# A change to a kernel

A Trainium2 kernel in Tile for eight cores. Each change is traced through the code before it is run; then its result is given, and at the end why.

## The inputs

The reference program's inputs, by name, type and shape, before any split over the cores:

~~~text
x: bfloat16 [8, 256, 48, 48]
L0_conv_W: bfloat16 [512, 256]
L0_conv_bias: bfloat16 [512]
L1_conv_norm_w: bfloat16 [2, 256]
L1_conv_norm_b: bfloat16 [2, 256]
L1_conv_in_proj_w: bfloat16 [2, 1024, 256]
L1_conv_conv_w: bfloat16 [2, 512, 4]
L1_conv_conv_b: bfloat16 [2, 512]
L1_conv_x_proj_w: bfloat16 [2, 48, 512]
L1_conv_dt_proj_w: bfloat16 [2, 512, 16]
L1_conv_dt_proj_b: bfloat16 [2, 512]
L1_conv_A_log: bfloat16 [2, 512, 16]
L1_conv_D_param: bfloat16 [2, 512]
L1_conv_out_proj_w: bfloat16 [2, 256, 512]
~~~

## The kernel

This version passes the check below.

~~~python
from concourse import mybir
import concourse.bass as bass
F32 = mybir.dt.float32
BF16 = mybir.dt.bfloat16
F16 = mybir.dt.float16
ACT = mybir.ActivationFunctionType
ALU = mybir.AluOpType
L = 2304
NB = 18
C = 256
DI = 512
NS = 16
CHUNKS = [(0, 384), (384, 896), (896, 1408), (1408, 1920), (1920, 2304)]
SG = 4
def input_shard_spec():
    return {"x": (("core_a", "core_b", "hbm"), None, None, None)}
def kernel(tc, ins, outs):
    nc = tc.nc
    with tc.sbuf_pool(name="const", bufs=1) as const, tc.tile_pool(
        name="dram", bufs=1, space=bass.MemoryType.DRAM
    ) as dram:
        with tc.block(schedule_with_timeline_sim=True):
            _body(tc, nc, ins, outs, const, dram)
def _body(tc, nc, ins, outs, const, dram):
    V, S, G, T = nc.vector, nc.scalar, nc.gpsimd, nc.tensor
    ident = const.tile([128, 128], BF16, name="ident")
    ident16 = const.tile([128, 128], F16, name="ident16")
    for t in (ident, ident16):
        G.memset(t[:], 1.0)
        G.affine_select(out=t[:], in_=t[:], pattern=[[-1, 128]], compare_op=ALU.is_equal,
                        fill=0.0, base=0, channel_multiplier=1)
    cen = const.tile([128, 2, 256], BF16, name="cen")
    G.memset(cen[:], -1.0 / 256)
    for a in range(2):
        G.affine_select(out=cen[:, a, a * 128:a * 128 + 128], in_=cen[:, a, a * 128:a * 128 + 128],
                        pattern=[[-1, 128]], compare_op=ALU.not_equal, fill=255.0 / 256, base=0,
                        channel_multiplier=1)
    gmat = const.tile([128, 128], F32, name="gmat")
    G.memset(gmat[:], 0.125)
    gv = gmat[:].rearrange("p (g j) -> p g j", j=8)
    G.affine_select(out=gv, in_=gv, pattern=[[-8, 16], [0, 8]], compare_op=ALU.is_ge,
                    fill=0.0, base=0, channel_multiplier=1)
    G.affine_select(out=gv, in_=gv, pattern=[[8, 16], [0, 8]], compare_op=ALU.is_ge,
                    fill=0.0, base=7, channel_multiplier=-1)
    ones = const.tile([1, 128], BF16, name="ones")
    V.memset(ones[:], 1.0)
    onec = const.tile([128, 1], BF16, name="onec")
    V.memset(onec[:], 1.0)
    onef = const.tile([128, 1], F32, name="onef")
    V.memset(onef[:], 1.0)
    onesq = const.tile([128, 128], BF16, name="onesq")
    V.memset(onesq[:], 1.0)
    eps5 = const.tile([128, 1], F32, name="eps5")
    V.memset(eps5[:], 1e-5)
    warm = const.tile([128, 1], F32, name="warm")
    S.activation(out=warm[:], in_=eps5[:], func=ACT.Ln)
    tid = const.tile([1, NB], F32, name="tid")
    for nt in range(NB):
        V.memset(tid[:, nt:nt + 1], 32.0 + nt)
    m102 = const.tile([1, 1], F32, name="m102")
    V.memset(m102[:], -1.02)
    mone = const.tile([128, 1], F32, name="mone")
    V.memset(mone[:], -1.0)
    mhalf = const.tile([128, 8], F32, name="mhalf")
    V.memset(mhalf[:], -0.5)
    x1 = const.tile([128, 2, L], F32, name="x1")
    bst1 = const.tile([128, 2, 9, 6], F32, name="bst1")
    gsc = const.tile([128, 2, 2, 2], F32, name="gsc")
    def gn_coeffs(bst, stage, wk, pp):
        mv = wk.tile([128, 2, 3], F32, name="mv", tag="mv")
        for a in range(2):
            V.bn_aggr(out=mv[:, a, 0:2], in_=bst[:, a, :, :].rearrange("p n s -> p (n s)"))
        V.tensor_tensor(out=mv[:, :, 2], in0=mv[:, :, 0], in1=mv[:, :, 0], op=ALU.mult)
        pg = pp.tile([128, 6], F32, name="pg", tag="tr", bufs=2)
        T.matmul(out=pg[:], lhsT=gmat[:], rhs=mv[:].rearrange("p a s -> p (a s)"), start=True, stop=True)
        gm = wk.tile([128, 2, 3], F32, name="gm", tag="gm")
        V.tensor_copy(out=gm[:].rearrange("p a s -> p (a s)"), in_=pg[:])
        var = wk.tile([128, 2, 2], F32, name="var", tag="var")
        V.scalar_tensor_tensor(out=var[:, :, 0], in0=gm[:, :, 1], scalar=1e-5, in1=gm[:, :, 2], op0=ALU.add, op1=ALU.add)
        V.tensor_tensor(out=var[:, :, 1], in0=gm[:, :, 0], in1=gm[:, :, 0], op=ALU.mult)
        V.tensor_tensor(out=var[:, :, 0], in0=var[:, :, 0], in1=var[:, :, 1], op=ALU.subtract)
        G.tensor_tensor(out=gsc[:, stage, :, 0], in0=var[:, :, 0], in1=mhalf[:, 0:2], op=ALU.pow)
        V.scalar_tensor_tensor(out=gsc[:, stage, :, 1], in0=gm[:, :, 0], scalar=-1.0, in1=gsc[:, stage, :, 0],
                               op0=ALU.mult, op1=ALU.mult)
    dds = [dram.tile([4, 128 * 2049], BF16, name=f"dd{q}") for q in range(2)]
    Wt = []
    with tc.sbuf_pool(name="s0", bufs=1) as p0, tc.psum_pool(name="ps0", bufs=1) as pp0:
        x_sb = p0.tile([128, 2, L], BF16, name="x_sb")
        xin = ins["x"][0].rearrange("c h w -> c (h w)").rearrange("(a p) t -> p a t", p=128)
        for a in range(2):
            (nc.sync if a == 0 else nc.scalar).dma_start(out=x_sb[:, a, :], in_=xin[:, a, :])
        wn = p0.tile([128, 4, 256], BF16, name="wn")
        nc.sync.dma_start(out=wn[:], in_=ins["L0_conv_W"].rearrange("(a p) c -> p a c", p=128))
        wb = p0.tile([1, 512], BF16, name="wb")
        nc.sync.dma_start(out=wb[:], in_=ins["L0_conv_bias"].rearrange("(a f) -> a f", a=1))
        bpb = p0.tile([128, 2], BF16, name="bpb")
        nc.scalar.dma_start(out=bpb[:], in_=ins["L0_conv_bias"][256:512].rearrange("(a p) -> p a", p=128))
        bp = p0.tile([128, 2], F32, name="bp")
        G.tensor_copy(out=bp[:], in_=bpb[:])
        wT = p0.tile([128, 2, 512], BF16, name="wT")
        for h in range(2):
            pt = pp0.tile([128, 512], BF16, name="pt", tag="tr", bufs=2)
            for a in range(4):
                T.transpose(out=pt[:, a * 128:(a + 1) * 128], in_=wn[:, a, h * 128:(h + 1) * 128], identity=ident[:])
            V.tensor_copy(out=wT[:, h, :], in_=pt[:])
        bst0 = p0.tile([128, 2, 6, 6], F32, name="bst0")
        for a in range(2):
            for j in range(6):
                V.bn_stats(out=bst0[:, a, j, :], in_=x_sb[:, a, j * 384:(j + 1) * 384])
        gn_coeffs(bst0, 0, p0, pp0)
        xg = p0.tile([128, 2, L], F16, name="xg")
        for a in range(2):
            V.tensor_scalar(out=xg[:, a, :], in0=x_sb[:, a, :], scalar1=gsc[:, 0, a, 0:1],
                            scalar2=gsc[:, 0, a, 1:2], op0=ALU.mult, op1=ALU.add)
        feat = p0.tile([128, NB, 256], BF16, name="feat")
        phT = p0.tile([128, 2, L], F16, name="phT")
        CH = [(j * 512, min(512, L - j * 512)) for j in range(5)]
        pos = x1
        rn = p0.tile([128, L], F32, name="rn", tag="E", bufs=3)
        for t0, w in CH:
            sq = p0.tile([128, 2, 512], BF16, name="sq", tag="sq", bufs=2)
            for a in range(2):
                pf = pp0.tile([128, 512], F32, name="pf", tag="S", bufs=5)
                for h in range(2):
                    T.matmul(out=pf[:, :w], lhsT=wT[:, h, 256 + a * 128:384 + a * 128], rhs=xg[:, h, t0:t0 + w],
                             start=(h == 0), stop=(h == 1))
                S.activation(out=sq[:, a, :w], in_=pf[:, :w], func=ACT.Square, bias=bp[:, a:a + 1])
                V.tensor_scalar(out=pos[:, a, t0:t0 + w], in0=pf[:, :w], scalar1=bp[:, a:a + 1], scalar2=None,
                                op0=ALU.add)
            pq = pp0.tile([128, 512], F32, name="pq", tag="tr", bufs=2)
            for a in range(2):
                T.matmul(out=pq[:, :w], lhsT=onesq[:], rhs=sq[:, a, :w], start=(a == 0), stop=(a == 1))
            V.tensor_scalar(out=rn[:, t0:t0 + w], in0=pq[:, :w], scalar1=1e-24, scalar2=None, op0=ALU.max)
        S.activation(out=rn[:], in_=rn[:], func=ACT.Ln)
        for t0, w in CH:
            S.activation(out=rn[:, t0:t0 + w], in_=rn[:, t0:t0 + w], func=ACT.Exp, scale=-0.5)
            for a in range(2):
                V.tensor_tensor(out=phT[:, a, t0:t0 + w], in0=pos[:, a, t0:t0 + w], in1=rn[:, t0:t0 + w], op=ALU.mult)
        late0 = p0.tile([128, 1], F32, name="late0")
        V.tensor_scalar(out=late0[:], in0=rn[:, 0:1], scalar1=0.0, scalar2=None, op0=ALU.mult)
        def features():
            for b2 in range(NB // 2):
                pf = pp0.tile([128, 2, 256], F32, name="pff", tag="tr", bufs=2)
                for b in range(2):
                    tb = b2 * 2 + b
                    for h in range(2):
                        T.matmul(out=pf[:, b, :], lhsT=xg[:, h, tb * 128:(tb + 1) * 128], rhs=wT[:, h, 0:256],
                                 start=(h == 0), stop=False)
                    T.matmul(out=pf[:, b, :], lhsT=ones[:], rhs=wb[:, 0:256], start=False, stop=True)
                S.copy(out=feat[:, b2 * 2:b2 * 2 + 2, :], in_=pf[:])
                yield
        def weights():
          for l in range(2):
            d = {}
            wl = p0.tile([128, 8, 256], BF16, name=f"wl{l}", tag="wl")
            nc.sync.dma_start(out=wl[:], in_=ins["L1_conv_in_proj_w"][l].rearrange("(a p) c -> p a c", p=128))
            cw = p0.tile([128, 4, 4], BF16, name="cw", tag="cw")
            nc.sync.dma_start(out=cw[:], in_=ins["L1_conv_conv_w"][l].rearrange("(a p) k -> p a k", p=128))
            cwf = p0.tile([128, 4, 4], F32, name="cwf", tag="cwf")
            G.tensor_copy(out=cwf[:], in_=cw[:])
            d["wc"] = const.tile([128, 2, 4, 512], BF16, name=f"wc{l}")
            d["wz"] = const.tile([128, 2, 512], BF16, name=f"wz{l}")
            for k in range(4):
                wk_ = p0.tile([128, 4, 256], BF16, name="wk", tag="wk", bufs=2)
                for i in range(4):
                    G.tensor_scalar(out=wk_[:, i, :], in0=wl[:, i, :], scalar1=cwf[:, i, k:k + 1], scalar2=1.0,
                                    op0=ALU.mult, op1=ALU.mult)
                for h in range(2):
                    pt = pp0.tile([128, 512], BF16, name="pt", tag="tr", bufs=2)
                    for i in range(4):
                        T.transpose(out=pt[:, i * 128:(i + 1) * 128], in_=wk_[:, i, h * 128:(h + 1) * 128],
                                    identity=ident[:])
                    S.copy(out=d["wc"][:, h, k, :], in_=pt[:])
                    yield
            for h in range(2):
                pt = pp0.tile([128, 512], BF16, name="pt", tag="tr", bufs=2)
                for i in range(4):
                    T.transpose(out=pt[:, i * 128:(i + 1) * 128], in_=wl[:, 4 + i, h * 128:(h + 1) * 128],
                                identity=ident[:])
                S.copy(out=d["wz"][:, h, :], in_=pt[:])
                yield
            ow = p0.tile([128, 2, 512], BF16, name="ow", tag="ow")
            nc.sync.dma_start(out=ow[:], in_=ins["L1_conv_out_proj_w"][l].rearrange("(a p) d -> p a d", p=128))
            d["ow"] = const.tile([128, 4, 256], BF16, name=f"owT{l}")
            for a in range(2):
                pt = pp0.tile([128, 512], F32, name="pt", tag="tr", bufs=2)
                for i in range(4):
                    src = [(a, ident[:])] if l else [(e, cen[:, e, a * 128:(a + 1) * 128]) for e in range(2)]
                    for k, (e, m) in enumerate(src):
                        T.matmul(out=pt[:, i * 128:(i + 1) * 128], lhsT=ow[:, e, i * 128:(i + 1) * 128], rhs=m,
                                 start=(k == 0), stop=(k == len(src) - 1))
                S.copy(out=d["ow"][:, :, a * 128:(a + 1) * 128], in_=pt[:].rearrange("p (i c) -> p i c", i=4))
                yield
            xp = p0.tile([48, 512], BF16, name="xp", tag="xp")
            nc.sync.dma_start(out=xp[:], in_=ins["L1_conv_x_proj_w"][l])
            d["xp"] = const.tile([128, 4, 48], BF16, name=f"xpT{l}")
            pt = pp0.tile([128, 4, 48], BF16, name="pt", tag="tr", bufs=2)
            for i in range(4):
                T.transpose(out=pt[:, i, :], in_=xp[:, i * 128:(i + 1) * 128], identity=ident[:48, :48])
            S.copy(out=d["xp"][:], in_=pt[:])
            yield
            dtn = p0.tile([128, 4, 16], BF16, name="dtn", tag="dtn")
            nc.sync.dma_start(out=dtn[:], in_=ins["L1_conv_dt_proj_w"][l].rearrange("(a p) r -> p a r", p=128))
            d["dtw"] = const.tile([16, 512], BF16, name=f"dtT{l}")
            pt = pp0.tile([16, 512], BF16, name="pt", tag="tr", bufs=2)
            for i in range(4):
                T.transpose(out=pt[:, i * 128:(i + 1) * 128], in_=dtn[:, i, :], identity=ident[:])
            S.copy(out=d["dtw"][:], in_=pt[:])
            yield
            al = p0.tile([128, 4, 16], BF16, name="al", tag="al")
            nc.sync.dma_start(out=al[:], in_=ins["L1_conv_A_log"][l].rearrange("(a p) s -> p a s", p=128))
            d["A"] = const.tile([128, 4, 16], F32, name=f"A{l}")
            S.activation(out=d["A"][:], in_=al[:], func=ACT.Exp, bias=late0[:])
            G.tensor_scalar(out=d["A"][:], in0=d["A"][:], scalar1=-1.0, scalar2=None, op0=ALU.mult)
            vec = p0.tile([128, 16], BF16, name="vec", tag="vec")
            for j, (nm, n) in enumerate((("conv_b", 4), ("dt_proj_b", 4), ("D_param", 4), ("norm_w", 2), ("norm_b", 2))):
                off = [0, 4, 8, 12, 14][j]
                nc.sync.dma_start(out=vec[:, off:off + n],
                                  in_=ins["L1_conv_" + nm][l].rearrange("(a p) -> p a", p=128))
            d["vec"] = const.tile([128, 16], F32, name=f"vec{l}")
            G.tensor_copy(out=d["vec"][:], in_=vec[:])
            d["dD"] = const.tile([128, 4, 128], BF16, name=f"dD{l}")
            for i in range(4):
                G.tensor_scalar(out=d["dD"][:, i, :], in0=ident[:], scalar1=d["vec"][:, 8 + i:9 + i], scalar2=1.0,
                                op0=ALU.mult, op1=ALU.mult)
            d["xn"] = const.tile([128, 2, L + 3], BF16, name=f"xn{l}")
            G.memset(d["xn"][:, :, 0:3], 0.0)
            d["hl"] = const.tile([128, 4, 16], F32, name=f"hl{l}")
            Wt.append(d)
            yield
        NG = 2
        W = NG * 128
        fl = p0.tile([1, NB], F32, name="fl")
        PTs = {}
        live = {}
        def av(ng, part=None):
            PT = PTs[ng]
            lo, hi = (0, W) if part is None else (part * 128, part * 128 + 128)
            n0 = ng * W + lo
            w = hi - lo
            po = pp0.tile([128, 2, W], F32, name="po", tag="av", bufs=1)
            for a in range(2):
                for mb in range(NB):
                    T.matmul(out=po[:, a, :w], lhsT=feat[:, mb, a * 128:(a + 1) * 128], rhs=PT[:, mb, lo:hi],
                             start=(mb == 0), stop=(mb == NB - 1))
            V.tensor_tensor(out=x1[:, :, n0:n0 + w], in0=po[:, :, :w], in1=x_sb[:, :, n0:n0 + w], op=ALU.add)
            if part != 0:
                for a in range(2):
                    V.bn_stats(out=bst1[:, a, ng, :], in_=x1[:, a, ng * W:(ng + 1) * W])
        def sums(ng):
            PT = PTs[ng]
            pt1 = pp0.tile([1, W], F32, name="pt1", tag="tr", bufs=2)
            for mb in range(NB):
                T.matmul(out=pt1[:], lhsT=onec[:], rhs=PT[:, mb, :], start=(mb == 0), stop=(mb == NB - 1))
            jk = p0.tile([1, W], F32, name="jk", tag="jk", bufs=2)
            for b in range(NG):
                sl = slice(b * 128, b * 128 + 128)
                S.activation(out=jk[:, sl], in_=pt1[:, sl], func=ACT.Relu, bias=m102[:],
                             accum_out=fl[:, ng * NG + b:ng * NG + b + 1])
        def to_PT(nt, P, rs, into=None):
            ng, b = divmod(nt, NG)
            if into is None and b == 0:
                PTs[ng] = p0.tile([128, NB, W], BF16, name="PT", tag="PT", bufs=3)
            rs_ = p0.tile([128, 1], F32, name="rs_", tag="rs_", bufs=2)
            G.tensor_tensor(out=rs_[:], in0=rs, in1=mone[:], op=ALU.pow)
            dg = p0.tile([128, 128], BF16, name="dg", tag="dg", bufs=2)
            G.tensor_scalar(out=dg[:], in0=ident[:], scalar1=rs_[:], scalar2=1.0, op0=ALU.mult, op1=ALU.mult)
            for mg in range(5):
                k = min(4, NB - mg * 4)
                pt = pp0.tile([128, 512], F32, name="ptm", tag="tr", bufs=2)
                for q in range(k):
                    mb = mg * 4 + q
                    T.matmul(out=pt[:, q * 128:(q + 1) * 128], lhsT=P[:, mb * 128:(mb + 1) * 128],
                             rhs=dg[:], start=True, stop=True)
                ev = V.tensor_copy if nt >= NB - 1 and mg % 2 else S.copy
                PT, c0 = into or (PTs[ng], b * 128)
                ev(out=PT[:, mg * 4:mg * 4 + k, c0:c0 + 128],
                   in_=pt[:, :k * 128].rearrange("p (q n) -> p q n", q=k))
        def sim(nt, j, tok=None):
            tok = slice(nt * 128, (nt + 1) * 128) if tok is None else tok
            w = min(512, L - j * 512)
            ps = pp0.tile([128, 512], F32, name="ps", tag="S", bufs=5)
            for h in range(2):
                T.matmul(out=ps[:, :w], lhsT=phT[:, h, tok],
                         rhs=phT[:, h, j * 512:j * 512 + w], start=(h == 0), stop=(h == 1))
            return ps, w
        def softmax16(m16):
            nb_ = p0.tile([128, 1], F32, name="nb", tag="nb", bufs=3)
            e16 = p0.tile([128, 16], F32, name="e16", tag="e16", bufs=3)
            sm = p0.tile([128, 1], F32, name="sm", tag="sm", bufs=3)
            V.tensor_scalar(out=nb_[:], in0=m16[:, 0:1], scalar1=-1.0, scalar2=None, op0=ALU.mult)
            S.activation(out=e16[:], in_=m16[:], func=ACT.Exp, bias=nb_[:], accum_out=sm[:])
            return nb_, e16, sm
        def front(nt):
            cand = p0.tile([128, NB, 8], F32, name="cand", tag="cand", bufs=2)
            cf = cand[:].rearrange("p c e -> p (c e)")
            banks = []
            for j in range(5):
                ps, w = sim(nt, j)
                banks.append((ps, w))
                nc_ = w // 128
                pv = ps[:, :w].rearrange("p (k c) -> p c k", c=nc_)
                for c in range(nc_):
                    V.max(out=cand[:, j * 4 + c, :], in_=pv[:, c, :])
            m16 = p0.tile([128, 16], F32, name="m16", tag="m16", bufs=3)
            V.max(out=m16[:, 0:8], in_=cf)
            c2 = p0.tile([128, NB * 8], F32, name="c2", tag="c2", bufs=1)
            V.match_replace(out=c2[:], in_to_replace=m16[:, 0:8], in_values=cf, imm_value=-1e30)
            V.max(out=m16[:, 8:16], in_=c2[:])
            nb_, e16, sm = softmax16(m16)
            E = p0.tile([128, L], F32, name="E", tag="E", bufs=3)
            for j, (ps, w) in enumerate(banks):
                S.activation(out=E[:, j * 512:j * 512 + w], in_=ps[:, :w], func=ACT.Exp, bias=nb_[:])
            live[nt] = (E, e16, sm)
        def back(nt):
            E, e16, sm = live.pop(nt)
            P = p0.tile([128, L], BF16, name="P", tag="P", bufs=2)
            if nt < NB - 2:
                M = p0.tile([128, L], BF16, name="M", tag="M", bufs=2)
                V.tensor_scalar(out=M[:], in0=E[:], scalar1=e16[:, 15:16], scalar2=None, op0=ALU.is_ge)
                G.tensor_tensor(out=P[:], in0=E[:], in1=M[:], op=ALU.mult)
            else:
                ac = p0.tile([128, 5], F32, name="ac", tag="ac", bufs=2)
                for j in range(5):
                    sl = slice(j * 512, min(L, j * 512 + 512))
                    V.scalar_tensor_tensor(out=P[:, sl], in0=E[:, sl], scalar=e16[:, 15:16], in1=E[:, sl],
                                           op0=ALU.is_ge, op1=ALU.mult, accum_out=ac[:, j:j + 1])
            to_PT(nt, P, sm[:])
            if nt >= NB - 2:
                r1 = p0.tile([128, 1], F32, name="r1", tag="r1", bufs=2)
                V.tensor_reduce(out=r1[:], in_=ac[:], axis=mybir.AxisListType.X, op=ALU.add)
                V.scalar_tensor_tensor(out=r1[:], in0=sm[:], scalar=-1.02, in1=r1[:], op0=ALU.mult, op1=ALU.add)
                V.tensor_scalar(out=flt[:, nt - NB + 2:nt - NB + 3], in0=r1[:], scalar1=0.0, scalar2=None, op0=ALU.max)
        zero = p0.tile([128, 2049], BF16, name="zero", tag="sq", bufs=2)
        G.memset(zero[:], 0.0)
        for q in range(2):
            for b in range(4):
                nc.sync.dma_start(out=dds[q][b, :].rearrange("(k x) -> k x", x=2049), in_=zero[:])
        wgen = weights()
        fgen = features()
        flt = p0.tile([128, 2], F32, name="flt")
        for nt in range(NB):
            front(nt)
            for _ in range(5 if nt else 1):
                next(fgen, None)
            if nt == NB - 1:
                av(NB // NG - 2)
                sums(NB // NG - 2)
            if nt >= 1:
                back(nt - 1)
            if nt >= 3 and (nt - 3) % NG == NG - 1:
                av((nt - 3) // NG)
                sums((nt - 3) // NG)
            if nt >= 2:
                for _ in range(2):
                    next(wgen, None)
        for _ in wgen:
            pass
        av(NB // NG - 1, 0)
        back(NB - 1)
        av(NB // NG - 1, 1)
        pz = pp0.tile([1, 2], F32, name="pz", tag="tr", bufs=2)
        T.matmul(out=pz[:], lhsT=onef[:], rhs=flt[:], start=True, stop=True)
        V.tensor_copy(out=fl[:, NB - 2:NB], in_=pz[:])
        V.tensor_scalar(out=fl[:], in0=fl[:], scalar1=0.0, scalar2=None, op0=ALU.is_gt)
        V.tensor_tensor(out=fl[:], in0=fl[:], in1=tid[:], op=ALU.mult)
        flm = p0.tile([1, 1], F32, name="flm")
        V.tensor_reduce(out=flm[:], in_=fl[:], axis=mybir.AxisListType.X, op=ALU.add)
        fli = p0.tile([1, 1], mybir.dt.int32, name="fli")
        V.tensor_copy(out=fli[:], in_=flm[:])
        flag = nc.values_load(fli[:], min_val=0, max_val=NB * 32 + NB * NB)
        def exact(tile_id):
            tok = bass.ds(tile_id * 128, 128)
            PT = p0.tile([128, NB, W], BF16, name="PT", tag="PT", bufs=3)
            Ss = p0.tile([128, L], F32, name="Ss", tag="E", bufs=3)
            cand = p0.tile([128, 5, 8], F32, name="cand5", tag="cand", bufs=2)
            for j in range(5):
                ps, w = sim(0, j, tok)
                V.max(out=cand[:, j, :], in_=ps[:, :w])
                S.copy(out=Ss[:, j * 512:j * 512 + w], in_=ps[:, :w])
            m16 = p0.tile([128, 16], F32, name="m16", tag="m16", bufs=3)
            V.max(out=m16[:, 0:8], in_=cand[:].rearrange("p c e -> p (c e)"))
            S2 = p0.tile([128, L], F32, name="S2", tag="E", bufs=3)
            V.match_replace(out=S2[:], in_to_replace=m16[:, 0:8], in_values=Ss[:], imm_value=-1e30)
            V.max(out=m16[:, 8:16], in_=S2[:])
            nb_, e16, sm = softmax16(m16)
            E = p0.tile([128, L], BF16, name="Eb", tag="M", bufs=2)
            S.activation(out=E[:], in_=Ss[:], func=ACT.Exp, bias=nb_[:])
            V.match_replace(out=S2[:], in_to_replace=m16[:, 8:16], in_values=S2[:], imm_value=-1e30)
            P = p0.tile([128, L], BF16, name="P", tag="P", bufs=2)
            for j in range(5):
                sl = slice(j * 512, min(L, j * 512 + 512))
                V.scalar_tensor_tensor(out=P[:, sl], in0=S2[:, sl], scalar=-1e29, in1=E[:, sl],
                                       op0=ALU.is_le, op1=ALU.mult)
            to_PT(0, P, sm[:], (PT, 0))
            po = pp0.tile([128, 2, W], F32, name="po", tag="av", bufs=1)
            for a in range(2):
                for mb in range(NB):
                    T.matmul(out=po[:, a, :128], lhsT=feat[:, mb, a * 128:(a + 1) * 128],
                             rhs=PT[:, mb, 0:128], start=(mb == 0), stop=(mb == NB - 1))
            V.tensor_tensor(out=x1[:, :, tok], in0=po[:, :, :128], in1=x_sb[:, :, tok], op=ALU.add)
            ng = tile_id // NG
            for a in range(2):
                V.bn_stats(out=bst1[:, a, bass.ds(ng, 1), :], in_=x1[:, a, bass.ds(ng * W, W)])
        with tc.If(flag != 0):
            with tc.If(flag < 64) as one:
                exact(nc.s_assert_within(
                    flag - 32, 0, NB - 1,
                    skip_runtime_bounds_check_because="32 <= flag < 32 + NB when one tile is flagged"))
            with one.Else():
                with tc.For_i(0, NB, 1) as each:
                    exact(each)
        gn_coeffs(bst1, 1, p0, pp0)
    with tc.sbuf_pool(name="s1", bufs=1) as p1, tc.psum_pool(name="ps1", bufs=1) as pp1:
        ygs = {}
        fr = {}
        def frontend(l, ci):
            d = Wt[l]
            t0, t1 = CHUNKS[ci]
            n = t1 - t0
            nb = n // 128
            first = l == 0 and ci == 0
            f = fr[(l, ci)] = dict(n=n, nb=nb, Cb=[], dB=[])
            rstd = p1.tile([128, 4, 2], F32, name="rstd", tag="rstd", bufs=2)
            jk2 = p1.tile([128, 256], BF16, name="jk2", tag="jk2", bufs=1)
            xnT = p1.tile([128, 4, 256], BF16, name="xnT", tag="xnT", bufs=1)
            if l == 0:
                xg1 = p1.tile([128, 2, 512], BF16, name="xg1", tag="xg1", bufs=1)
                for a in range(2):
                    S.activation(out=xg1[:, a, :n], in_=x1[:, a, t0:t1], func=ACT.Identity,
                                 scale=gsc[:, 1, a, 0:1], bias=gsc[:, 1, a, 1:2])
            srcs = []
            for b in range(nb):
                if b % 2 == 0:
                    src2 = pp1.tile([128, 2, 256], F32, name="src", tag="misc", bufs=2)
                src = src2[:, b % 2, :]
                srcs.append(src)
                if l == 0:
                    for a in range(2):
                        T.matmul(out=src, lhsT=xg1[:, a, b * 128:(b + 1) * 128], rhs=cen[:, a, :],
                                 start=(a == 0), stop=(a == 1))
                else:
                    yg = ygs[(0, ci)]
                    for i in range(4):
                        T.matmul(out=src, lhsT=yg[:, i, b * 128:(b + 1) * 128], rhs=Wt[0]["ow"][:, i, :],
                                 start=(i == 0), stop=(i == 3))
            yield
            for b in range(nb):
                S.activation(out=jk2[:], in_=srcs[b], func=ACT.Square, accum_out=rstd[:, b, 1:2])
            G.tensor_scalar(out=rstd[:, :nb, 1], in0=rstd[:, :nb, 1], scalar1=1.0 / 256, scalar2=1e-5,
                            op0=ALU.mult, op1=ALU.add)
            G.tensor_tensor(out=rstd[:, :nb, 0], in0=rstd[:, :nb, 1], in1=mhalf[:, 0:nb], op=ALU.pow)
            yield
            for b in range(nb):
                S.activation(out=xnT[:, b, :], in_=srcs[b], func=ACT.Copy, scale=rstd[:, b, 0:1])
            for a in range(2):
                pt = pp1.tile([128, 512], BF16, name="ptx", tag="misc", bufs=2)
                for b in range(nb):
                    T.transpose(out=pt[:, b * 128:(b + 1) * 128], in_=xnT[:, b, a * 128:(a + 1) * 128],
                                identity=ident[:])
                S.activation(out=d["xn"][:, a, 3 + t0:3 + t1], in_=pt[:, :n], func=ACT.Identity,
                             scale=d["vec"][:, 12 + a:13 + a], bias=d["vec"][:, 14 + a:15 + a])
            yield
            v = p1.tile([128, 4, 512], BF16, name="v", tag="v", bufs=1)
            xz = p1.tile([128, 8, 512], BF16, name="xz", tag="xz", bufs=2)
            xc = f["xc"] = xz[:, 0:4, :]
            zs = f["zs"] = xz[:, 4:8, :]
            for i in range(4):
                pc = pp1.tile([128, 512], F32, name="pc", tag="misc", bufs=2)
                m = 0
                for k in range(4):
                    for h in range(2):
                        T.matmul(out=pc[:, :n], lhsT=d["wc"][:, h, k, i * 128:(i + 1) * 128],
                                 rhs=d["xn"][:, h, t0 + k:t1 + k], start=(m == 0), stop=(m == 7))
                        m += 1
                if first and i % 2:
                    V.tensor_scalar(out=v[:, i, :n], in0=pc[:, :n], scalar1=d["vec"][:, i:i + 1], scalar2=None,
                                    op0=ALU.add)
                else:
                    S.activation(out=v[:, i, :n], in_=pc[:, :n], func=ACT.Identity, bias=d["vec"][:, i:i + 1])
                yield
            def zmm(i):
                pc = pp1.tile([128, 512], F32, name="pz", tag="misc", bufs=2)
                for h in range(2):
                    T.matmul(out=pc[:, :n], lhsT=d["wz"][:, h, i * 128:(i + 1) * 128],
                             rhs=d["xn"][:, h, 3 + t0:3 + t1], start=(h == 0), stop=(h == 1))
                return pc
            pz = [zmm(0), zmm(1)]
            S.activation(out=xc[:, :, :n], in_=v[:, :, :n], func=ACT.Silu)
            for i in range(4):
                S.activation(out=zs[:, i, :n], in_=pz[i][:, :n], func=ACT.Silu)
                if i < 2:
                    pz.append(zmm(i + 2))
            yield
            px = pp1.tile([48, 512], F32, name="px", tag="misc", bufs=2)
            for i in range(4):
                T.matmul(out=px[:, :n], lhsT=d["xp"][:, i, :], rhs=xc[:, i, :n], start=(i == 0), stop=(i == 3))
            xd = p1.tile([48, 512], BF16, name="xd", tag="xd", bufs=2)
            S.copy(out=xd[:, :n], in_=px[:, :n])
            cd = dram.tile([16, n], BF16, name=f"cd{l}_{ci}")
            nc.sync.dma_start(out=cd[:], in_=xd[32:48, :n])
            BT = p1.tile([128, 4, 16], BF16, name="BT", tag="BT", bufs=2)
            pb = pp1.tile([128, 4, 16], F32, name="pb", tag="misc", bufs=2)
            for b in range(nb):
                for i in range(4):
                    T.matmul(out=pb[:, b, :], lhsT=xc[:, i, b * 128:(b + 1) * 128], rhs=d["xp"][:, i, 16:32],
                             start=(i == 0), stop=(i == 3))
            S.copy(out=BT[:, :nb, :], in_=pb[:, :nb, :])
            if not first:
                dflat = dds[(ci + l) % 2]
                for b in range(nb):
                    nc.sync.dma_start(out=dflat[b, :].rearrange("(k x) -> k x", x=2049)[:, 0:2048:128], in_=BT[:, b, :])
                dd = dflat[:, 0:128 * 2048].rearrange("b (k x) -> k b x", x=2048)
            dt = f["dt"] = p1.tile([128, 4, 512], BF16, name="dt", tag="dt", bufs=2)
            for i in range(4):
                pd = pp1.tile([128, 512], F32, name="pd", tag="misc", bufs=2)
                T.matmul(out=pd[:, :n], lhsT=d["dtw"][:, i * 128:(i + 1) * 128], rhs=xd[0:16, :n],
                         start=True, stop=True)
                S.activation(out=dt[:, i, :n], in_=pd[:, :n], func=ACT.Softplus, bias=d["vec"][:, 4 + i:5 + i])
            yield
            for sg in range(NS // SG):
                cb = p1.tile([128, SG, 512], BF16, name="cb", tag="cb", bufs=5)
                nc.sync.dma_start(
                    out=cb[:, :, :n],
                    in_=cd[sg * SG:(sg + 1) * SG, :].rearrange("(o s) t -> o s t", o=1).to_broadcast([128, SG, n]))
                f["Cb"].append(cb)
                db = p1.tile([128, 4, SG, 128], BF16, name="db", tag="db", bufs=6)
                if first:
                    for b in range(nb):
                        G.affine_select(
                            out=db[:, b, :, :],
                            in_=BT[:, b, sg * SG:(sg + 1) * SG].unsqueeze(2).to_broadcast([128, SG, 128]),
                            pattern=[[0, SG], [1, 128]], compare_op=ALU.is_equal, fill=0.0, base=0,
                            channel_multiplier=-1)
                else:
                    nc.sync.dma_start(out=db[:, :nb, :, :],
                                      in_=dd[:, 0:nb, 0:2048].rearrange("k b (s t) -> k b s t", t=128)
                                      [:, :, sg * SG:(sg + 1) * SG, :])
                f["dB"].append(db)
            yield
            uT = f["uT"] = p1.tile([128, 4, 512], BF16, name="uT", tag="uT", bufs=2)
            u = p1.tile([128, 4, 512], BF16, name="u", tag="v", bufs=1)
            V.tensor_tensor(out=u[:, :, :n], in0=dt[:, :, :n], in1=xc[:, :, :n], op=ALU.mult)
            for b in range(nb):
                pt = pp1.tile([128, 512], BF16, name="ptu", tag="misc", bufs=2)
                for i in range(4):
                    T.transpose(out=pt[:, i * 128:(i + 1) * 128], in_=u[:, i, b * 128:(b + 1) * 128],
                                identity=ident[:])
                (V.tensor_copy if first else S.copy)(out=uT[:, b, :], in_=pt[:])
        def exps(l, ci, step):
            d = Wt[l]
            f = fr[(l, ci)]
            n = f["n"]
            i, sg = divmod(step, NS // SG)
            if step == 0:
                f["a"] = {}
                if ci:
                    ae = p1.tile([128, 4, 16], F32, name="ae", tag="ae", bufs=2)
                    G.tensor_tensor(out=ae[:], in0=d["A"][:], in1=f["dt"][:, :, 0:1].to_broadcast([128, 4, 16]),
                                    op=ALU.mult)
                    S.activation(out=ae[:], in_=ae[:], func=ACT.Exp)
                    f["ah"] = p1.tile([128, 4, 16], BF16, name="ah", tag="ah", bufs=2)
                    f["ae"] = ae
            if sg == 0 and ci:
                G.tensor_tensor(out=f["ah"][:, i, :], in0=f["ae"][:, i, :], in1=d["hl"][:, i, :], op=ALU.mult)
            for q in range(SG):
                s = sg * SG + q
                a_ = p1.tile([128, 512], BF16, name="a_", tag="a", bufs=10)
                S.activation(out=a_[:, :n], in_=f["dt"][:, i, :n], func=ACT.Exp, scale=d["A"][:, i, s:s + 1])
                f["a"][(i, s)] = a_
        def inputs_(l, ci, step):
            f = fr[(l, ci)]
            i, sg = divmod(step, NS // SG)
            f["b"] = []
            for q in range(SG):
                s = sg * SG + q
                b_ = pp1.tile([128, 512], F32, name="b_", tag="b", bufs=4)
                for b in range(f["nb"]):
                    T.matmul(out=b_[:, b * 128:(b + 1) * 128], lhsT=f["uT"][:, b, i * 128:(i + 1) * 128],
                             rhs=f["dB"][sg][:, b, q, :], start=True, stop=(b > 0 or ci == 0))
                    if b == 0 and ci:
                        T.matmul(out=b_[:, 0:1], lhsT=ident[:], rhs=f["ah"][:, i, s:s + 1], start=False, stop=True)
                f["b"].append(b_)
        def scan(l, ci, step):
            d = Wt[l]
            f = fr[(l, ci)]
            n = f["n"]
            i, sg = divmod(step, NS // SG)
            if step == 0:
                ygs[(l, ci)] = p1.tile([128, 4, 512], BF16, name="yg", tag="yg", bufs=2)
            h = p1.tile([128, SG, 512], BF16, name="h", tag="h", bufs=3)
            ch = f["ch"] = p1.tile([128, SG, 512], BF16, name="ch", tag="ch", bufs=2)
            for q in range(SG):
                V.tensor_tensor_scan(out=h[:, q, :n], data0=f["a"].pop((i, sg * SG + q))[:, :n],
                                     data1=f["b"][q][:, :n], initial=0.0, op0=ALU.mult, op1=ALU.add)
            if ci < len(CHUNKS) - 1:
                G.tensor_copy(out=d["hl"][:, i, sg * SG:(sg + 1) * SG], in_=h[:, :, n - 1])
            G.tensor_tensor(out=ch[:, :, :n], in0=h[:, :, :n], in1=f["Cb"][sg][:, :, :n], op=ALU.mult)
        def outs_(l, ci, step):
            d = Wt[l]
            f = fr[(l, ci)]
            n = f["n"]
            i, sg = divmod(step, NS // SG)
            if sg == 0:
                f["y"] = pp1.tile([128, 512], F32, name="y", tag="y", bufs=2)
                T.matmul(out=f["y"][:, :n], lhsT=d["dD"][:, i, :], rhs=f["xc"][:, i, :n], start=True, stop=False)
            for q in range(SG):
                T.matmul(out=f["y"][:, :n], lhsT=ident[:], rhs=f["ch"][:, q, :n], start=False,
                         stop=(sg == NS // SG - 1 and q == SG - 1))
            if sg == NS // SG - 1:
                def gate(y=f["y"]):
                    V.tensor_tensor(out=ygs[(l, ci)][:, i, :n], in0=y[:, :n], in1=f["zs"][:, i, :n], op=ALU.mult)
                return gate
        nC = len(CHUNKS)
        evs = [dram.tile([8, 128, 2 * (t1 - t0)], BF16, name=f"every{c}") for c, (t0, t1) in enumerate(CHUNKS)]
        seq = [(0, 0), (0, 1)]
        for ci in range(2, nC):
            seq += [(1, ci - 2), (0, ci)]
        seq += [(1, nC - 2), (1, nC - 1)]
        for _ in frontend(0, 0):
            pass
        with tc.collective(replica_groups=[list(range(8))], shared_outs=[e[:] for e in evs], sems=nC) as cc:
            def project(ci):
                t0, t1 = CHUNKS[ci]
                n = t1 - t0
                pos_ = []
                for a in range(2):
                    po = pp1.tile([128, 512], F32, name="pof", tag="misc", bufs=2)
                    for i in range(4):
                        T.matmul(out=po[:, :n], lhsT=Wt[1]["ow"][:, i, a * 128:(a + 1) * 128],
                                 rhs=ygs[(1, ci)][:, i, :n], start=(i == 0), stop=(i == 3))
                    pos_.append(po)
                return pos_
            def finish(ci, pos_):
                t0, t1 = CHUNKS[ci]
                n = t1 - t0
                fin = p1.tile([128, 2 * n], BF16, name=f"fin{ci}", tag="fin", bufs=2)
                for a in range(2):
                    V.tensor_tensor(out=fin[:, a * n:(a + 1) * n], in0=pos_[a][:, :n], in1=x1[:, a, t0:t1], op=ALU.add)
                inc = cc.remote_dma_broadcast_einops(evs[ci][:], fin[:], remote_sem=cc.sems[ci],
                                                     repeat="R p f -> S R p f")
                cc.wait_inc(cc.sems[ci], inc, acquire=[evs[ci][:]])
                for r in range(8):
                    o = outs[0][r].rearrange("c h w -> c (h w)").rearrange("(a p) t -> p a t", p=128)
                    nc.sync.dma_start(out=o[:, :, t0:t1], in_=evs[ci][r].rearrange("p (a t) -> p a t", a=2))
            steps = [(l, ci, st) for l, ci in seq for st in range(16)]
            exps(*steps[0])
            inputs_(*steps[0])
            exps(*steps[1])
            due = {}
            nG = len(steps)
            gen = None
            with tc.manual_schedule(engines={mybir.EngineType.DVE, mybir.EngineType.Activation}):
                for g in range(nG + 4):
                    live_ = g < nG
                    if live_:
                        l, ci, st = steps[g]
                        scan(l, ci, st)
                    for fn in due.pop(g, ()):
                        fn()
                    if g + 1 < nG:
                        inputs_(*steps[g + 1])
                    if g + 2 < nG:
                        exps(*steps[g + 2])
                    if live_:
                        gate = outs_(l, ci, st)
                        if gate:
                            gd = g + 2 if g + 1 < nG else g + 1
                            due.setdefault(gd, []).append(gate)
                            if st == 15 and l == 1:
                                def fin_(ci=ci, gd=gd):
                                    p = project(ci)
                                    due.setdefault(gd + 1, []).append(lambda: finish(ci, p))
                                due[gd].append(fin_)
                        if st == 2 - 1:
                            k = g // 16
                            gen = frontend(*seq[k + 1]) if k + 1 < len(seq) else iter(())
                        if st >= 2:
                            next(gen, None)
                        if st == 13:
                            for _ in gen:
                                pass
~~~

## The check

Each version is built for the chip and then run in the instruction-level simulator with its race detector on. The run must end, and the outputs must be finite and agree with the reference within bounds. A version can fail by a data race, a semaphore race, a deadlock, NaN or inf, wrong values, a read of memory that it has not written, or a refusal by the build. The simulator fills memory that was never written with NaN and refuses most reads of bytes that still belong to an earlier tile. Tile gives a tile its slot at its first write; tiles of one tag take their slots in the order in which the code first writes them, while other ready work may be reordered; a deadlock over slots is found when the kernel is built.

## Change 1, to the kernel above

~~~diff
--- before.py
+++ after.py
@@ -538,6 +538,8 @@
                                       [:, :, sg * SG:(sg + 1) * SG, :])
                 f["dB"].append(db)
             yield
+            yield
+            yield
             uT = f["uT"] = p1.tile([128, 4, 512], BF16, name="uT", tag="uT", bufs=2)
             u = p1.tile([128, 4, 512], BF16, name="u", tag="v", bufs=1)
             V.tensor_tensor(out=u[:, :, :n], in0=dt[:, :, :n], in1=xc[:, :, :n], op=ALU.mult)
@@ -610,7 +612,11 @@
             if sg == NS // SG - 1:
                 def gate(y=f["y"]):
                     V.tensor_tensor(out=ygs[(l, ci)][:, i, :n], in0=y[:, :n], in1=f["zs"][:, i, :n], op=ALU.mult)
-                return gate
+                def evac(y=f["y"]):
+                    ye = p1.tile([128, 512], BF16, name="ye", tag="ye", bufs=2)
+                    S.copy(out=ye[:, :n], in_=y[:, :n])
+                    return lambda: gate(ye)
+                return gate, evac
         nC = len(CHUNKS)
         evs = [dram.tile([8, 128, 2 * (t1 - t0)], BF16, name=f"every{c}") for c, (t0, t1) in enumerate(CHUNKS)]
         seq = [(0, 0), (0, 1)]
@@ -648,6 +654,7 @@
             inputs_(*steps[0])
             exps(*steps[1])
             due = {}
+            late = {}
             nG = len(steps)
             gen = None
             with tc.manual_schedule(engines={mybir.EngineType.DVE, mybir.EngineType.Activation}):
@@ -664,19 +671,27 @@
                         exps(*steps[g + 2])
                     if live_:
                         gate = outs_(l, ci, st)
+                        k = g // 16
                         if gate:
-                            gd = g + 2 if g + 1 < nG else g + 1
-                            due.setdefault(gd, []).append(gate)
+                            gate, evac = gate
+                            if 0 < k < len(seq) - 1:
+                                gd = g + 4
+                                late.setdefault(g + 3, []).append((evac, gd))
+                            else:
+                                gd = g + 2 if g + 1 < nG else g + 1
+                                due.setdefault(gd, []).append(gate)
                             if st == 15 and l == 1:
                                 def fin_(ci=ci, gd=gd):
                                     p = project(ci)
                                     due.setdefault(gd + 1, []).append(lambda: finish(ci, p))
-                                due[gd].append(fin_)
-                        if st == 2 - 1:
-                            k = g // 16
+                                due.setdefault(gd, []).append(fin_)
+                        for ev, gd_ in late.pop(g, ()):
+                            due.setdefault(gd_, []).insert(0, ev())
+                        start = 2 if k + 1 == 2 else 0
+                        if st == start:
                             gen = frontend(*seq[k + 1]) if k + 1 < len(seq) else iter(())
-                        if st >= 2:
+                        if st >= start:
                             next(gen, None)
-                        if st == 13:
+                        if st == 14:
                             for _ in gen:
                                 pass
~~~

### Trace

1. The hunks in order.
   - Hunk 1 adds two `yield`s in `frontend`, before `uT`.
   - Hunk 2 adds `evac`, which copies PSUM `y` (tag "y", bufs 2) to a BF16 SBUF tile `ye` (tag "ye", bufs 2) on ScalarE. `outs_` now returns a pair.
   - Hunk 3 adds the dict `late`.
   - Hunk 4 moves gates of middle blocks (0 < k < 9) from g+2 to g+4 with the copy at g+3. It starts `gen` at st 0, or at st 2 when `k + 1 == 2`, and drains it at st 14 instead of 13.

2. Block list. `seq` comes out as 0:(0,0), 1:(0,1), 2:(1,0), 3:(0,2), 4:(1,1), 5:(0,3), 6:(1,2), 7:(0,4), 8:(1,3), 9:(1,4). `len(seq)` is 10, so `0 < k < len(seq) - 1` covers k = 1 to 8.

3. Yield count in `frontend`: one after the src matmuls, one after rstd, one after xn, four in the pc loop, one after Silu, one after dt, one after cb/db, plus two new. That is 12, so the 13th `next` runs the uT part. With start 0 it falls at st 12; with start 2 it falls at st 14. The first reader is `inputs_(*steps[g + 1])` at st 15, and `exps` for the next block's step 0, called at st 14, needs only `f["dt"]`, made by the ninth `next` (st 8 or st 10). These close.

4. Is `evac` legal, and is its y alive? ScalarE may read PSUM, and the output is SBUF BF16. `gate(ye)` reads two SBUF inputs on VectorE, both 128 partitions starting at 0. For a step g with sg 3, `evac` is issued at g+3. The y tag has two slots: the next y is first written at g+1, and the one needing this slot at g+5. `ye` is written at g+3 and read at the start of g+4, before the next `evac` at g+7. The closures hold `i`, `f`, `n` of their own `outs_` call. This closes.

5. Does the order inside `due` hold for `fin_`? At step 15 of a middle l = 1 block, `fin_` is appended to `due[g+4]`. At g+3 the gate goes in with `.insert(0, ev())`, so the gate precedes `project`, and `finish` follows at g+5. For block 8, g = 143: `late[146]`, `due[147]`, `due[148]`; g reaches 163, so all are popped.

6. Can the misc PSUM tag (bufs 2) lock with `project` now at st 3 and `finish` at st 4 of blocks 3, 5 and 7? The frontend fills src at st 0, reads it at st 1 and st 2, and passes ptx at st 2. At st 3 two `pof` tiles take the slots, and then pc of the same step waits for `finish`. ScalarE stalls on pc at st 3 until VectorE does scan st 4 and then `finish`. Scan st 4 needs `exps` issued at st 2 and `inputs_` issued at st 3 before `next(gen)`. Neither lies behind the stalled pc copy on ScalarE, so no cycle forms there.

7. Do cb and db, now asked for at st 9 rather than st 11, lock? db has 6 slots: the third tile of the next block needs the current block's sg 0 tile, last read by `inputs_` of step 12, issued at st 11. cb has 5 slots: the second needs scan step 12. The waiting writers are DMAs on `nc.sync`. No instruction on VectorE or ScalarE before st 15 needs those tiles, since uT depends on `dt` and `xc` only. No cycle is seen.

8. xz (bufs 2): the next block's xz is first written by Silu at st 7. The previous block's `zs` is last read by its i = 3 gate at st 3. This closes.

9. The producer side of the layer-1 frontend: are all four columns of `ygs[(0, ci)]` written before `T.matmul(out=src, lhsT=yg[:, i, b * 128:(b + 1) * 128], ...)`? This matmul sits in the first `next`.
   - Block 2, (1,0), runs its frontend during k = 1 and reads the output of block 0. Block 0 has k = 0, so its i = 3 gate (g = 15) is due at 17. `start` is 2, so the read comes at g = 18. The write comes first.
   - Block 4, (1,1), runs its frontend during k = 3, at g = 48, and reads block 1. The last gate of block 1 (g = 31) is due at 35. The write comes first.
   - Block 6 reads block 3 at g = 80, with the last gate at 67. Block 8 reads block 5 at g = 112, with the last gate at 99. Both are fine.
   - Block 9, (1,4), runs its frontend during k = 8 and reads block 7, (0,4), the block just before. `k + 1` is 9, so `start` is 0 and the first `next` is at g = 128.

10. The last case by hand. Block 7 covers g = 112 to 127. Its gates come from g = 115, 119, 123, 127.
    - g = 115: `evac` at 118, gate at 119.
    - g = 119: `evac` at 122, gate at 123.
    - g = 123: `evac` at 126, gate at 127.
    - g = 127: `late[130]`, gate in `due[131]`.

    At g = 128 the frontend issues, for b = 0, 1, 2 and i = 0 to 3, matmuls that read `yg[:, 3, ...]`. The only writer of `ygs[(0, 4)][:, 3, :384]` is created by `evac` at g = 130 and issued at g = 131. In the code's order the read precedes the write by three steps.

11. Could the dependency tracking save it? Semaphores follow the traced order: a read with no earlier write of those bytes gets no wait on the later gate. The later gate instead waits for the matmul as a write after read. The reverse order is impossible, so this is no chance race.

12. What are the bytes? `yg` has two slots, first written in order by block, so block 7 takes the slot of block 5, (0,3). Its slot is claimed at g = 119 by the i = 0 gate; columns 0 to 2 are new by 127, but column 3 still holds block 5's bytes. The check refuses most reads of bytes belonging to an earlier tile. The old version read at st 2 (g = 130), after the gate at 129, which shows why the special case for `k + 1 == 2` exists; the matching distance at the end of `seq` is not covered.

13. Slot deadlock through yg: block 9 takes block 7's slot at its own first gate, g = 149 (step 147, k = 9, g+2). Every reader and writer of block 7's tile is issued by 131. Block 8's first gate at 135 needs block 6's tile, whose `project` was at 115. No cycle, so the build is not stopped here.

14. Weighing. Data paths, PSUM slots and operand legality close, and no deadlock was found. The certain fault is the frontend of (1,4) reading column 3 of `ygs[(0, 4)]` at g = 128, before the gate at g = 131. If stale bytes were let through, chunk 4 would be wrong, but the refusal of an earlier tile's bytes should be met first. The forecast is a read of data not yet written by this tile.

Verdict before the run: it reads memory that it has not written, or goes out of bounds (chance of passing: 3 in 100).

### Result

The version read memory that it had not written, or went out of bounds.

~~~text
concourse.bass_interp.WorkerFailure: Worker process crashed during simulation: 2 (exit code 1), 3 (exit code 1), 4 (exit code 1), 6 (exit code 1), 7 (exit code 1)
Worker 2 raised RuntimeError: Attempt to read data for sbuf tensor yg_9526 (id: 1209) accessed memory that's potentially conflicting with
- yg_7683 (line 592, id: 965)
(The other workers' errors are in this exception's `raised`, and on stderr.)
~~~

## Trying a fix

Steps 9, 10 and 12 found this. `yg_9526` is the read tile, likely that of (0,4), and `yg_7683`, to whose line 592 belongs, likely the slot's earlier holder (0,3). Only the last frontend needs a later start: at st 3, its first `next` follows the gate of g = 131.

~~~diff
--- before.py
+++ after.py
@@ -688,5 +688,5 @@
                         for ev, gd_ in late.pop(g, ()):
                             due.setdefault(gd_, []).insert(0, ev())
-                        start = 2 if k + 1 == 2 else 0
+                        start = 2 if k + 1 == 2 else 3 if k + 1 == len(seq) - 1 else 0
                         if st == start:
                             gen = frontend(*seq[k + 1]) if k + 1 < len(seq) else iter(())
~~~

At g = 131 the `due` loop issues the gate before `next(gen)` issues the src matmuls, so column 3 has its writer first. Twelve `next` calls fall at st 3 to 14 and the drain at st 14 emits uT, before `inputs_` at st 15. `dt` comes at st 11, before `exps` at st 14. The new risk is a slot cycle in block 8, but no project runs there. A hidden second fault remains possible. Chance of passing: 90 in 100.

The patched version passed the check.

The run confirms that start 3 puts the read of column 3 behind its gate, and that the build found no slot cycle; the patched version was not run on a chip. The patch cures the fault. As it moves only the frontend of (1,4), the pass also shows that the tile refused before was that of (0,4). It gives up the start at st 0 for one frontend, (1,4), and its uT part moves from st 12 to st 14. Block 7's gates at g+2 with start 2 would be another place to mend.

## Why change 1 failed

The rule that decides comes from the check: most reads of bytes still belonging to an earlier tile are refused, the src matmul's read of column 3 among them. Before the change the gate at g+2 = 129 and the first `next` at st 2, g = 130, kept write before read.

A chip would be harmed: the code orders the read before the write, so the last chunk of layer 1 would use stale data.

The trace in hindsight. The forecast was right. Steps 9 and 10 decided it, by comparing each layer-1 frontend's first `next` with the last gate of its layer-0 chunk; step 12 added the slot's earlier owner. These three hold.

The result bears out step 12: the read was refused. Since the failing version reached the simulator, the build was not stopped by a slot deadlock, which agrees with steps 6, 7 and 13. Step 11's claim that no wait on the later gate arises rests on dependency tracking in traced order, and the refusal agrees with it. The patched version moved only the start of the last frontend and passed, so no second fault was hidden behind the first in this check.

To carry over. When a change delays a producer or advances a consumer in a hand-ordered software pipeline, compare the step of the last write with that of the first read for every block pair, especially the head and tail, where the usual spacing between producer and consumer shrinks.
